# Moving the fp16 low-half split of every third tile from the Vector engine to the Tensor and Scalar engines

A Trainium2 kernel in raw Bass, reviewed for correctness before it was run.

## The reference

~~~python
import numpy as np
import jax
import jax.numpy as jnp
def _softmax(x, axis=-1):
    return jax.nn.softmax(x, axis=axis)
def _gelu(x):
    return jax.nn.gelu(x, approximate=True)
def _silu(x):
    return jax.nn.silu(x)
def _sigmoid(x):
    return jax.nn.sigmoid(x)
def _layernorm(x, axis=-1, eps=1e-5):
    m = jnp.mean(x, axis=axis, keepdims=True)
    v = jnp.var(x, axis=axis, keepdims=True)
    return (x - m) / jnp.sqrt(v + eps)
def _scatter_add(tgt, idx, src, axis=0):
    return tgt.at[idx].add(src)
def _segment_sum(src, seg, n):
    return jax.ops.segment_sum(src, seg, n)
kernel_name = 'mk_conv_preact_d2_conv_nchw16_cb7268'
def setup_inputs(seed: int = 0):
    np.random.seed(seed)
    _w = jnp.asarray
    def _rec_inputs():
        import jax
        import jax.numpy as jnp
        _gk = jax.random.key(seed)
        x = -0.0001546 + 1 * jax.random.normal(jax.random.fold_in(_gk, 1), (1, 16, 2048, 2048), jnp.float32)
        return x
    x = _rec_inputs()
    def _L0_conv_setup():
        import jax, jax.numpy as jnp
        import numpy as np
        N, C, H, W = (2, 16, 2048, 2048)
        R, S = (6, 11)
        PAD_H, PAD_W = (5, 5)
        key = jax.random.key(seed)
        k1, k2 = jax.random.split(key)
        x = jax.random.normal(k1, (N, C, H, W), dtype=jnp.float32)
        weight = jax.random.normal(k2, (C, R, S), dtype=jnp.float32) * 0.1
        return {'x': x, 'weight': weight}
    _L0_conv_all = _L0_conv_setup()
    _L0_conv_in = {k: v for k, v in _L0_conv_all.items() if k in ('weight', )}
    del _L0_conv_all
    def _L1_conv_setup():
        import jax, jax.numpy as jnp
        import numpy as np
        key = jax.random.key(seed)
        ks = jax.random.split(key, 7)
        B, H, N = (2, 16, 2048)
        DIM = 64
        qk_dots = jax.random.normal(ks[0], (B, H, N, N), dtype=jnp.float32)
        W1 = jax.random.normal(ks[1], (1, DIM), dtype=jnp.float32) / 1.0
        b1 = jnp.zeros((DIM,), dtype=jnp.float32)
        W2 = jax.random.normal(ks[2], (DIM, DIM), dtype=jnp.float32) / np.sqrt(DIM)
        b2 = jnp.zeros((DIM,), dtype=jnp.float32)
        W3 = jax.random.normal(ks[3], (DIM, H), dtype=jnp.float32) / np.sqrt(DIM)
        b3 = jnp.zeros((H,), dtype=jnp.float32)
        return {'qk_dots': qk_dots, 'W1': W1, 'b1': b1, 'W2': W2, 'b2': b2, 'W3': W3, 'b3': b3}
    _L1_conv_all = _L1_conv_setup()
    _L1_conv_in = {k: v for k, v in _L1_conv_all.items() if k in ('W1', 'b1', 'W2', 'b2', 'W3', 'b3', )}
    del _L1_conv_all
    return {
        "x": x,
        "L0_conv_weight": _L0_conv_in["weight"],
        "L1_conv_W1": _L1_conv_in["W1"],
        "L1_conv_b1": _L1_conv_in["b1"],
        "L1_conv_W2": _L1_conv_in["W2"],
        "L1_conv_b2": _L1_conv_in["b2"],
        "L1_conv_W3": _L1_conv_in["W3"],
        "L1_conv_b3": _L1_conv_in["b3"],
    }
def reference(x, L0_conv_weight, L1_conv_W1, L1_conv_b1, L1_conv_W2, L1_conv_b2, L1_conv_W3, L1_conv_b3):
    import jax
    import jax.numpy as jnp
    def _L0_conv_ref(x, weight):
        import jax, jax.numpy as jnp
        import numpy as np
        N, C, H, W = (2, 16, 2048, 2048)
        R, S = (6, 11)
        PAD_H, PAD_W = (5, 5)
        causal_mask = jnp.tril(jnp.ones((H, W), dtype=bool))
        xm = jnp.where(causal_mask, x, jnp.zeros((), x.dtype))
        y = jax.lax.conv_general_dilated(xm, weight[:, None, :, :], window_strides=(1, 1), padding=((PAD_H, R - 1 - PAD_H), (PAD_W, S - 1 - PAD_W)), dimension_numbers=('NCHW', 'OIHW', 'NCHW'), feature_group_count=C)
        return jnp.where(causal_mask, y, jnp.zeros((), y.dtype))
    def _L1_conv_ref(qk_dots, W1, b1, W2, b2, W3, b3):
        import jax, jax.numpy as jnp
        import numpy as np
        n = qk_dots.shape[-1]
        dtype = qk_dots.dtype
        pos = jnp.arange(-n + 1, n, dtype=dtype)[:, None]
        h = jax.nn.relu(pos @ W1 + b1)
        h = jax.nn.relu(h @ W2 + b2)
        table = h @ W3 + b3
        idx = jnp.arange(n)[:, None] - jnp.arange(n)[None, :] + (n - 1)
        bias = table[idx]
        bias = jnp.transpose(bias, (2, 0, 1))
        return qk_dots + bias
    def _gn(v, G=8, eps=1e-5):
        B_, C_, H_, W_ = v.shape
        g = v.reshape(B_, G, C_ // G, H_, W_)
        m = jnp.mean(g, axis=(2, 3, 4), keepdims=True)
        s = jnp.var(g, axis=(2, 3, 4), keepdims=True)
        return ((g - m) / jnp.sqrt(s + eps)).reshape(v.shape)
    def _ln_c(v, eps=1e-6):
        m = jnp.mean(v, axis=1, keepdims=True)
        s = jnp.var(v, axis=1, keepdims=True)
        return (v - m) / jnp.sqrt(s + eps)
    def _ln_t(v, eps=1e-5):
        m = jnp.mean(v, axis=-1, keepdims=True)
        s = jnp.var(v, axis=-1, keepdims=True)
        return (v - m) / jnp.sqrt(s + eps)
    def _to_tokens(v):
        B_, C_, H_, W_ = v.shape
        return v.reshape(B_, C_, H_ * W_).transpose(0, 2, 1)
    def _from_tokens(t, like):
        B_, C_, H_, W_ = like.shape
        return t.transpose(0, 2, 1).reshape(B_, C_, H_, W_)
    x = x + _L0_conv_ref(_gn(x), L0_conv_weight)
    x = x + _L1_conv_ref(_gn(x), L1_conv_W1, L1_conv_b1, L1_conv_W2, L1_conv_b2, L1_conv_W3, L1_conv_b3)
    return x
_drawn_inputs = setup_inputs
def setup_inputs(seed=0):
    import zlib
    import numpy as np
    out = dict(_drawn_inputs(seed))
    spreads = {'L1_conv_b1': (0.0, 2.0), 'L1_conv_b2': (0.0, 2.0), 'L1_conv_b3': (0.0, 2.0)}
    factors = {'x': 8.0, 'L0_conv_weight': 38.509}
    for name, (base, spread) in spreads.items():
        noise = np.random.default_rng([zlib.crc32(name.encode()), seed]).standard_normal(out[name].shape)
        drawn = base * np.exp(spread * noise) if base else spread * noise
        out[name] = jnp.asarray(drawn.astype(out[name].dtype))
    for name, factor in factors.items():
        out[name] = (out[name] * factor).astype(out[name].dtype)
    return out
~~~

## The kernel before

This version passed the check below.

Parts that the change does not touch are left out, as marked.

~~~python
import concourse.bass as bass
from concourse import mybir
from contextlib import ExitStack
def preact_conv_kernel(nc, x, wflip, w1, b1, w2, b2, w3, b3, out):
    f32, f16, bf16 = mybir.dt.float32, mybir.dt.float16, mybir.dt.bfloat16
    ALU = mybir.AluOpType
    ACT = mybir.ActivationFunctionType
    AX = mybir.AxisListType
    _, CH, HH, WW = x.shape
    _, TR, TS = wflip.shape
    DIM = w2.shape[0]
    P, K, BW = 128, 4, 512
    CPG = 2
    G = CH // CPG
    NBAND = HH // (P * K)
    XC = P // K
    NPC = 4
    TIN = NPC * XC
    PADC = TS // 2
    TOUT = TIN - PADC
    STEP = TIN - 2 * PADC
    WC = XC + TS - 1
    NE = TR + K - 1
    ROWN = CPG * HH * WW
    EPS = 1e-5
    WSCALE = 256.0
    NB3 = 3
    AHEAD = 4
    def band_tiles(b):
        return -(-(BW * (b + 1) - TOUT) // STEP) + 1
    TILES = [(c, b, t) for c in range(CPG) for b in range(NBAND) for t in range(band_tiles(b))]
    NT = len(TILES)
    NTC = NT // CPG
    MAXT = band_tiles(NBAND - 1)
    is_diag = [STEP * t + TIN > BW * b for c, b, t in TILES]
    DIAG_BEFORE = [sum(is_diag[:n]) for n in range(NT + 1)]
    ND = DIAG_BEFORE[NT]
    EDGES = [(n, BW * (b + 1) - STEP * (t + 1)) for n, (c, b, t) in enumerate(TILES)
             if b < NBAND - 1 and t == band_tiles(b) - 1 and BW * (b + 1) > STEP * (t + 1)]
    assert all(w <= XC - STEP % XC for _, w in EDGES)
    edges_before = lambda n: sum(e < n for e, _ in EDGES)
    NEDGE = len(EDGES)
    LOWER = [(c, b, q) for c in range(CPG) for b in range(NBAND) for q in range(b + 1)]
    NL = len(LOWER)
    first_tile = {blk: next(n for n, (c, b, t) in enumerate(TILES)
                            if (c, b) == blk[:2] and STEP * t + TIN > BW * blk[2]) for blk in LOWER}
    last_tile = {blk: next(n for n, (c, b, t) in enumerate(TILES)
                           if (c, b) == blk[:2] and STEP * t + TOUT >= BW * (blk[2] + 1)) for blk in LOWER}
    def units_of(c, b, q0, q1):
        odd = (q1 - q0) % 2
        return ([(c, b, q0, 1, r, 2) for r in (0, 2)] if odd else []) + [
            (c, b, q, 2, r, 1) for q in range(q0 + odd, q1, 2) for r in range(K)]
    KEPT = [u for c in range(CPG) for u in [(c, 2, 0, 1, 0, 4), (c, 2, 1, 2, 0, 2), (c, 2, 1, 2, 2, 2),
                                            (c, 3, 0, 2, 0, 2), (c, 3, 0, 2, 2, 2), (c, 3, 2, 2, 0, 2), (c, 3, 2, 2, 2, 2)]]
    STREAM = [u for c in range(CPG) for b in range(NBAND)
              for u in (units_of(c, b, 0, b + 1) if b < 2 else []) + units_of(c, b, b + 1, NBAND)]
    NU = len(STREAM)
    NR = 2 * len(KEPT)
    first_use = lambda u: first_tile[u[:3]]
    A_EARLY = [(0, b, q, 1, r, 2) for b in range(2) for q in range(b + 1) for r in (0, 2)]
    A_STREAM = [u for c in range(CPG) for b in range(NBAND)
                for u in units_of(c, b, b + 1 if c == 0 and b < 2 else 0, NBAND)]
    NA = len(A_STREAM)
    N_ENTRIES = CPG * NBAND * NBAND * K
    NAB, NUB = 4, 4
    UPPER_PER_CH = NBAND * (NBAND - 1) // 2
    LO_ENTRIES = CPG * (NBAND * NBAND - UPPER_PER_CH) * K
    BIAS_LOAD, BIAS_SHIFT = {1: 43}, {1: 46}
    U_WINDOW = ((3, 41), (47, 87))
    A_LO, A_END = -16, 73
    U_WEIGHT = lambda n: 1.8 if n < 10 else 1.5 if n > 82 else 1.0
    U_ON_DVE = lambda n, u: n > 85 or (u % 2 == 1 if n > 78 or 36 < n < 42 else u % 4 == 3)
    NEXT_BIAS_LOAD = 89
    TRANSIT_LOAD = {1: {(0, 0): 24, (1, 0): 31, (1, 1): 37}, 0: {(0, 0): 54, (1, 0): 59, (1, 1): 63}}
    EARLY_STATS = (60, 62, 65, 67, 70, 72)
    W_LOAD, W_BUILD = {1: 10, 0: 55}, {1: 20, 0: 65}
# ... lines 77 to 79 left out
    FINISH_LO = STATS2 + 1
# ... lines 81 to 83 left out
    PIECES = []
# ... lines 85 to 94 left out
    NPIECE = len(PIECES)
# ... lines 96 to 99 left out
    KEPT_LEAD = 15
# ... lines 101 to 109 left out
    def a_items(positions, s, n, do_a, do_next):
        at_start = isinstance(s, int) and s == 0 and n == 0
        now = [(s, a) for a, at in enumerate(positions) if at == n or (at_start and at < 0)]
        return (now if do_a else []) + [(s + 1, a) for a, at in enumerate(positions) if do_next and at == n - NT]
    def plan(do_a, do_b, do_c, on_dve=None):
        traffic = [0.0] * (NT + 8)
        lap = do_a and do_b and do_c
# ... lines 117 to 169 left out
    STEADY = plan(True, True, True)
    on_dve = STEADY.on_dve
    u_before = [[sum(v == d for v in on_dve[:u]) for u in range(NU + 1)] for d in (False, True)]
    N_DVE, N_POOL = u_before[1][NU], u_before[0][NU]
    xv = x.rearrange("o c (b p k) w -> (o c) b p k w", p=P, k=K)
    ov = out.rearrange("o c (b p k) w -> (o c) b p k w", p=P, k=K)
    taps_dram = nc.dram_tensor("taps_scratch", [CH * TR, XC * WC], f32, kind="Internal").ap()
    taps_v = taps_dram.rearrange("(c r) (p j) -> c p r j", r=TR, j=WC)
    NPOS = 2 * HH
    bias_dram = nc.dram_tensor("bias_scratch", [CH, NPOS], f32, kind="Internal").ap()
    VLO = -(WW - 1)
    NV = BW * (NBAND - 1) + K - 1 - VLO + 1
    ctx = ExitStack()
    with ctx:
        def sb(name, shape, dt):
            return ctx.enter_context(nc.sbuf_tensor(name, shape, dt))
        def sem(name):
            return ctx.enter_context(nc.semaphore(name))
        transit = {b: sb(f"band{b}", [P, K, BW * (b + 1)], f32) for b in (0, 1)}
        kept = {(c, b): sb(f"kept_c{c}_band{b}", [P, K, BW * (b + 1)], f32)
                for c in range(CPG) for b in (2, 3)}
        def slot(c, b):
            return transit[b] if b < 2 else kept[(c, b)]
        bias = sb("bias", [P, NV], f32)
        abuf = sb("abuf", [P, NAB, 2, BW], f32)
        ubuf = sb("ubuf", [P, NUB, 2, BW], f32)
        xn = sb("xn", [P, NB3, NPC, K, XC], f32)
        XT = sb("XT", [P, NB3, 2, NPC, P + 2], f16)
        halo = sb("halo", [P, MAXT, 2, NPC, 2], f16)
        wstage = sb("wstage", [P, NE, WC], f32)
        wsplit = sb("wsplit", [P, CPG, 2, NE, WC], f16)
        MLO = -STEP * (band_tiles(0) - 1) - (TIN - 1)
        MW = 728
        mask = sb("mask", [P, MW], bf16)
        ident = sb("ident", [P, P], f32)
        entries = sb("entries", [P, N_ENTRIES, 6], f32)
        nxt = sb("nxt", [P, 3], f32)
        normp = sb("normp", [P, 2], f32)
        cur = sb("cur", [P, 4], f32)
        outp = sb("outp", [P, 2], f32)
        wback = sb("wback", [P, CPG], f32)
        def col(t, i):
            return t[:, i:i + 1]
        wsc = sb("wsc", [P, CH, 2], f32)
        sums = sb("sums", [P, NT], f32)
        squares = sb("squares", [P, NPIECE], f32)
        t1 = sb("t1", [P, 16], f32)
        t2 = sb("t2", [P, 16], f32)
        small = sb("small", [DIM, 8], f32)
        w2s = sb("w2s", [DIM, DIM], f32)
        w3s = sb("w3s", [DIM, CH], f32)
        psT = [ctx.enter_context(nc.psum_tensor(f"psT{i}", [P, NPC, P], f32)) for i in range(NB3)]
        psY = [ctx.enter_context(nc.psum_tensor(f"psY{i}", [P, K, TIN], f32)) for i in range(NB3)]
        total = ctx.enter_context(nc.psum_tensor("total", [P, BW], f32))
        ones = sb("ones", [P, P], f32)
        junk = ctx.enter_context(nc.psum_tensor("junk", [P, BW], f32))
        def flat(t):
# ... lines 227 to 266 left out
        w_loaded = sem("w_loaded")
        w_built = sem("w_built")
        w_hi_built = sem("w_hi_built")
        wback_ready = sem("wback_ready")
        diag_normed = sem("diag_normed")
        xn_ready = sem("xn_ready")
        transposed = sem("transposed")
        hi_ready = sem("hi_ready")
        lo_ready = sem("lo_ready")
        halo_zeroed = sem("halo_zeroed")
        halo_in = sem("halo_in")
        halo_out = sem("halo_out")
        edge_copied = sem("edge_copied")
        convolved = sem("convolved")
        conv_masked = sem("conv_masked")
        evicted = sem("evicted")
        pieces_done = sem("pieces_done")
        tiles_summed = sem("tiles_summed")
        squares_read = sem("squares_read")
# ... lines 286 to 294 left out
        def chan(g, c):
            return CPG * g + c
        def wait(eng, s, value):
            if not isinstance(value, int) or value > 0:
                eng.wait_ge(s, value)
        def wait_alone(eng, s, value):
            if not isinstance(value, int) or value > 0:
                eng.wait_ge(s, value)
                eng.nop(nofuse=True)
        def part(t, u, r=0, rows=None):
            c, b, q, nq, r0, nr = u
            return t[:, r0 + r:r0 + (r + rows if rows else nr), BW * q:BW * (q + nq)]
        def unit_of(t, i, u):
            return t[:, i, :, :].rearrange("p h w -> p (h w)").rearrange("p (r w) -> p r w", r=u[5])
        BIAS_KEPT = 1 - BW - VLO
        def bias_at(u, r=0, rows=None):
            c, b, q, nq, r0, nr = u
            start = r0 + r + BW * b - BW * q - VLO
            full = bias[:, :]
            return bass.AP(full.tensor, start, [[full.ap[0][0], P], [1, rows or nr], [-1, BW * nq]])
        def out_columns(b, t):
            return (0 if t == 0 else PADC), min(TOUT, BW * (b + 1) - STEP * t)
        def mask_at(b, t, c0, c1):
            start = BW * b - STEP * t - c0 - MLO
            full = mask[:, :]
            return bass.AP(full.tensor, start, [[full.ap[0][0], P], [1, K], [-1, c1 - c0]])
        block = ctx.enter_context(nc.Block())
        def stages(eng, stage):
            stage(0, True, False, False, True)
            stage(1, True, True, False, True)
            with eng.Fori(2, G - 1) as s:
                stage(s, True, True, True, True)
            stage(G - 1, True, True, True, False)
            stage(G, False, True, True, False)
            stage(G + 1, False, False, True, False)
        @block.sync
        def _(sp):
# ... lines 332 to 342 left out
            sp.dma_start(bass.AP(taps_dram.tensor, 0, [[XC * WC, CH * TR], [WC + 1, XC], [1, TS]]),
                         bass.AP(wflip.tensor, 0, [[TS, CH * TR], [0, XC], [1, TS]])).then_inc(taps_stored, 16)
            def stage(s, do_a, do_b, do_c, do_next):
                p, ga, gb, gc = plan(do_a, do_b, do_c, on_dve), s, s - 1, s - 2
                if isinstance(s, int) and s == 1:
# ... lines 348 to 351 left out
                for n in range(NT):
# ... lines 353 to 379 left out
                    if do_b:
# ... lines 381 to 384 left out
                        if n == NEXT_BIAS_LOAD:
                            load_bias(gb, 0)
            def load_kept(g, blk, h):
                c, b = blk[:2]
# ... lines 389 to 396 left out
                        i = LOWER.index((1 - c, b, q))
                        wait_alone(sp, pieces_done, NPIECE * (g - 1 + c) + piece_end[i] if c or not isinstance(g, int) or g else 0)
                        sp.dma_start(transit[b][:, :, BW * q:BW * (q + 1)],
                                     xv[chan(g, c), b][:, :, BW * q:BW * (q + 1)]
                                     ).then_inc(x_loaded[(c, b, q)], 16)
            def load_taps(g, c):
                sp.wait_ge(taps_stored, 16)
                wait_alone(sp, w_built, chan(g, c))
                if isinstance(g, int) and g == 0 and c == 0:
                    sp.wait_ge(const_ready, 7)
                for k in range(K):
                    sp.dma_start(wstage[XC * k:XC * (k + 1), k:k + TR, :], taps_v[chan(g, c)]
                                 ).then_inc(w_loaded, 16)
            def load_bias(g, c):
                wait_alone(sp, kept_done, g * NR + c * (NR // 2))
                for done, of in ((u_added, u_before[0]), (u_finished, u_before[1])):
                    wait_alone(sp, done, g * of[NU] + c * of[NU // 2])
                row = bias_dram[bass.ds(chan(g, c), 1), :]
                src = bass.AP(row.tensor, row.offset, [[K, P], [1, NV]])
                sp.dma_start(bias[:, :], src).then_inc(bias_loaded, 16)
            stages(sp, stage)
        @block.scalar
        def _(act):
            act.wait_ge(small_loaded, 96)
            act.wait_ge(pos_ready, 1)
            act.wait_ge(const_ready, 7)
            nc.scalar.activation(h1, pos_in, ACT.Relu, bias=small[:, 1:2], scale=small[:, 0:1]).then_inc(h1_ready, 1)
            for j in range(NPOS // BW):
                cols = slice(j * BW, (j + 1) * BW)
                act.wait_ge(mlp2_done, j + 1)
                nc.scalar.activation(h2[:, cols], psT[j % 2][0:DIM, :, :].rearrange("p a b -> p (a b)"),
                                     ACT.Relu, bias=small[:, 2:3]).then_inc(h2_ready, 1)
                act.wait_ge(mlp3_done, j + 1)
                nc.scalar.activation(table[:, cols], psY[j % 2][0:CH, :, :].rearrange("p a b -> p (a b)"),
                                     ACT.Identity, bias=small[0:CH, 3:4]).then_inc(table_ready, 1)
            def norm(g, n):
                c, b, t = TILES[n]
                N = NT * g + n
                for q in range(b + 1):
                    if first_tile[(c, b, q)] == n:
                        if b < 2:
                            act.wait_ge(x_loaded[(c, b, q)], 16 * (chan(g, c) + 1))
                        for blk in KEPT:
                            if blk[:3] == (c, b, q):
                                act.wait_ge(kept_loaded[blk], 32 * (g + 1))
                wait(act, transposed, N - NB3 + 1)
                if n > 0 and is_diag[n - 1] and not is_diag[n]:
                    act.wait_ge(xn_ready, N)
# ... lines 445 to 454 left out
            def split_hi(g, n):
                N = NT * g + n
                act.wait_ge(transposed, N + 1)
                wait(act, convolved, N - NB3 + 1)
                wait(act, halo_out, N - NB3 + 1)
                for e, _ in EDGES:
                    if n == e + NB3:
                        act.wait_ge(edge_copied, 16 * K * (NEDGE * g + edges_before(n)))
                nc.scalar.copy(XT[:, n % NB3, 0, :, 2:P + 2], psT[n % NB3][:, :, :]).then_inc(hi_ready, 1)
            def copy_edge(g, n, w):
                c, b, t = TILES[n]
                act.wait_ge(lo_ready, NT * g + n + 1)
                act.wait_ge(halo_zeroed, chan(g, c) + 1)
                piece_i, col = divmod(STEP, XC)
                for k in range(K):
                    act.dma_start(halo[XC * k:XC * k + w, t + 1, :, 0, :],
                                  XT[XC * k + col:XC * k + col + w, n % NB3, :, piece_i, P:P + 2]
                                  ).then_inc(edge_copied, 16)
            def piece(g, j):
                _, i, r, nr, c0, c1, done = PIECES[j]
                c, b, q = LOWER[i]
                act.wait_ge(evicted, NT * g + done + 1)
                if j == 0:
                    act.wait_ge(cur_ready, 2 * g + 2)
                    wait(act, squares_read, g)
                wait(act, pieces_done, NPIECE * g + j)
                nc.scalar.activation(junk[:, 0:nr * (c1 - c0)].rearrange("p (r c) -> p r c", r=nr),
                                     slot(c, b)[:, r:r + nr, BW * q + c0:BW * q + c1], ACT.Square,
# ... lines 483 to 508 left out
                act.dma_start(part(ov[chan(g, c), b], STREAM[u]), unit_of(ubuf, u % NUB, STREAM[u])
                              ).then_inc(u_stored[u % NUB], 16)
            def stage(s, do_a, do_b, do_c, do_next):
                p, ga, gb, gc = plan(do_a, do_b, do_c, on_dve), s, s - 1, s - 2
                for n in range(NT):
                    if do_c:
                        for j in range(NPIECE):
                            if PIECES[j][0] == NT + n:
                                piece(gc, j)
                    if n + 2 < NT:
                        if do_b:
                            split_hi(gb, n + 2)
                    elif do_a:
                        split_hi(ga, n + 2 - NT)
                    if n + AHEAD < NT:
                        if do_b:
                            norm(gb, n + AHEAD)
                    elif do_a:
                        if n + AHEAD == NT:
                            act.wait_ge(gn1_ready, 2 * ga + 2)
                        norm(ga, n + AHEAD - NT)
                    if do_b:
                        for e, w in EDGES:
                            if e == n:
                                copy_edge(gb, e, w)
                        for j in range(NPIECE):
                            if PIECES[j][0] == n:
                                piece(gb, j)
                        for i, at in spill_pos.items():
                            if at == n:
# ... lines 539 to 568 left out
        def _(dve):
# ... lines 570 to 576 left out
            nc.vector.scalar_tensor_tensor(out=hiw, in0=low, scalar=-1.0, in1=hiw, op0=ALU.mult,
                                           op1=ALU.max).then_inc(scale_chain, 1)
            dve.wait_ge(scale_chain, 3)
            nc.vector.tensor_scalar(low, hiw, 1e-30, None, ALU.max).then_inc(scale_chain, 1)
            dve.wait_ge(scale_chain, 4)
            nc.vector.tensor_scalar(wsc[:, :, 1], low, 1.0 / WSCALE, None, ALU.mult).then_inc(scale_chain, 1)
            dve.wait_ge(scale_chain, 5)
            nc.vector.reciprocal(wsc[:, :, 0], wsc[:, :, 1]).then_inc(scale_chain, 1)
            def split_lo(g, n):
                N = NT * g + n
                dve.wait_ge(hi_ready, N + 1)
                nc.vector.tensor_tensor(XT[:, n % NB3, 1, :, 2:P + 2], psT[n % NB3][:, :, :],
                                        XT[:, n % NB3, 0, :, 2:P + 2], ALU.subtract).then_inc(lo_ready, 1)
            def evict(g, n):
                c, b, t = TILES[n]
                N = NT * g + n
                c0, c1 = out_columns(b, t)
                y = psY[n % NB3][:, :, c0:c1]
                xs = slot(c, b)[:, :, STEP * t + c0:STEP * t + c1]
                dve.wait_ge(convolved, N + 1)
                if n % NTC == 0:
                    dve.wait_ge(wback_ready, chan(g, c) + 1)
                if is_diag[n]:
# ... lines 600 to 614 left out
            def stream_stats(g, a):
                uses = (NA - a % NAB + NAB - 1) // NAB
                if a == 0:
                    wait(dve, s1_chain, 11 * g - 8)
                dve.wait_ge(a_loaded[a % NAB], 16 * (g * uses + a // NAB + 1))
                take_stats(A_STREAM[a], lambda q, r: abuf[:, a % NAB, q + r, :]).then_inc(a_done, 1)
            def early_stats(g, i):
# ... lines 622 to 624 left out
                take_stats(A_EARLY[i], lambda q, r: transit[b][:, r0 + r, BW * (q0 + q):BW * (q0 + q + 1)]
                           ).then_inc(early_done, 1)
            def inv_root(v, t, chain, base, root, g):
                dve.wait_ge(root, 2 * g + 2)
                nc.vector.reciprocal(t[:, 7:8], t[:, 6:7]).then_inc(chain, 1)
                dve.wait_ge(chain, base + 1)
                nc.vector.scalar_tensor_tensor(out=t[:, 8:9], in0=t[:, 7:8], scalar=t[:, 5:6], in1=t[:, 6:7],
                                               op0=ALU.mult, op1=ALU.add).then_inc(chain, 1)
                dve.wait_ge(chain, base + 2)
                nc.vector.tensor_scalar(t[:, 8:9], t[:, 8:9], 0.5, None, ALU.mult).then_inc(chain, 1)
                dve.wait_ge(chain, base + 3)
                nc.vector.reciprocal(t[:, 9:10], t[:, 8:9]).then_inc(chain, 1)
                dve.wait_ge(chain, base + 4)
            L1 = 11
            def stats1(g, part):
# ... lines 640 to 647 left out
                elif part == 1:
                    dve.wait_ge(s1_summed, 2 * g + 1)
                    nc.vector.tensor_scalar(col(nxt, 0), total[:, 0:1], 1.0 / P, None, ALU.mult).then_inc(s1_chain, 1)
                    dve.wait_ge(s1_chain, base + 4)
                    nc.vector.tensor_tensor(t1[:, 10:11], t1[:, 0:1], col(nxt, 0), ALU.subtract
                                            ).then_inc(s1_chain, 1)
                    dve.wait_ge(s1_chain, base + 5)
                    nc.vector.scalar_tensor_tensor(out=t1[:, 3:4], in0=t1[:, 10:11], scalar=t1[:, 10:11],
                                                   in1=t1[:, 1:2], op0=ALU.mult, op1=ALU.add).then_inc(s1_chain, 1)
# ... lines 657 to 660 left out
                else:
                    inv_root(g, t1, s1_chain, base + 6, s1_root, g)
                    nc.vector.scalar_tensor_tensor(out=t1[:, 11:12], in0=t1[:, 9:10], scalar=-1.0, in1=col(nxt, 0),
                                                   op0=ALU.mult, op1=ALU.mult).then_inc(s1_chain, 1)
                    dve.wait_ge(s1_chain, base + 11)
            def hand_over_norm(ga, gb):
                if gb is not None:
                    dve.wait_ge(diag_normed, ND * (gb + 1))
                nc.vector.tensor_copy(normp[:, 0:1], t1[:, 9:10]).then_inc(gn1_ready, 1)
                nc.vector.tensor_copy(normp[:, 1:2], t1[:, 11:12]).then_inc(gn1_ready, 1)
            def hand_over_sums(g):
                nc.vector.tensor_copy(cur[:, 0:3], nxt[:, :]).then_inc(cur_ready, 1)
                nc.vector.tensor_scalar(col(cur, 3), col(nxt, 0), -1.0, None, ALU.mult).then_inc(cur_ready, 1)
            NUP = float(CPG * UPPER_PER_CH * K * BW)
            L2 = 13
# ... lines 676 to 678 left out
            def stats2(g, part):
                base = g * L2
                def link(i, ins):
                    ins.then_inc(s2_chain, 1)
                    dve.wait_ge(s2_chain, base + i)
                if part == 0:
                    dve.wait_ge(pieces_done, NPIECE * (g + 1))
# ... lines 686 to 704 left out
                else:
                    wait(dve, u_scaled, N_POOL * g)
                    inv_root(g, t2, s2_chain, base + 8, s2_root, g)
                    link(13, nc.vector.tensor_scalar(col(outp, 0), t2[:, 9:10], 1.0, None, ALU.add))
# ... lines 709 to 714 left out
            def build_weights(g, c):
                sc = wsc[:, bass.ds(chan(g, c), 1), 0]
                dve.wait_ge(w_loaded, 16 * K * (chan(g, c) + 1))
                wait(dve, convolved, NT * g if c else NT * (g - 1) + NTC)
                if isinstance(g, int) and g == 0 and c == 0:
                    dve.wait_ge(scale_chain, 6)
# ... lines 721 to 737 left out
            def finish_stream(g, u):
# ... lines 739 to 742 left out
                nc.vector.scalar_tensor_tensor(out=v, in0=v, scalar=col(outp, 0), in1=bias_at(STREAM[u]),
                                               op0=ALU.mult, op1=ALU.add).then_inc(u_finished, 1)
            def stage(s, do_a, do_b, do_c, do_next):
                p, ga, gb, gc = plan(do_a, do_b, do_c, on_dve), s, s - 1, s - 2
                for n in range(NT):
# ... lines 748 to 776 left out
                    if do_a:
# ... lines 778 to 784 left out
                        if n == HAND_OVER_NORM:
                            hand_over_norm(ga, gb if do_b else None)
                    if do_b and n == W_BUILD[1]:
                        build_weights(gb, 1)
            stages(dve, stage)
        @block.gpsimd
        def _(pool):
            nc.gpsimd.iota(pos_in, pattern=[[1, NPOS]], base=-(HH - 1), channel_multiplier=0,
                           allow_small_or_imprecise_dtypes=True).then_inc(pos_ready, 1)
            nc.gpsimd.memset(mask[:, :], 1.0).then_inc(const_ready, 1)
            nc.gpsimd.memset(ident[:, :], 0.0).then_inc(const_ready, 1)
            nc.gpsimd.memset(xn[:, :, :, :, :], 0.0).then_inc(const_ready, 1)
            nc.gpsimd.memset(wstage[:, :, :], 0.0).then_inc(const_ready, 1)
            nc.gpsimd.memset(ones[:, :], 1.0).then_inc(const_ready, 1)
            pool.wait_ge(const_ready, 5)
            nc.gpsimd.affine_select(out=mask[:, :], in_=mask[:, :], pattern=[[1, MW]], compare_op=ALU.is_ge,
                                    fill=0.0, base=MLO, channel_multiplier=K).then_inc(const_ready, 1)
            nc.gpsimd.affine_select(out=ident[:, :], in_=ident[:, :], pattern=[[-1, P]], compare_op=ALU.not_equal,
                                    fill=1.0, base=0, channel_multiplier=1).then_inc(const_ready, 1)
            pool.wait_ge(const_ready, 7)
            def mask_tile(g, n):
                c, b, t = TILES[n]
                pool.wait_ge(diag_normed, ND * g + DIAG_BEFORE[n] + 1)
                v = xn[:, n % NB3, :, :, :]
                m = mask_at(b, t, 0, TIN)
                m = bass.AP(m.tensor, m.offset, [m.ap[0], [-XC, NPC], [1, K], [-1, XC]])
                nc.gpsimd.tensor_tensor(v, v, m, ALU.mult).then_inc(xn_ready, 1)
            def halo_from(g, n):
                c, b, t = TILES[n]
                N = NT * g + n
                if n % NTC == 0:
                    wait_alone(pool, halo_out, N)
                    nc.gpsimd.memset(halo[:, :, :, :, :], 0.0).then_inc(halo_zeroed, 1)
                    wait_alone(pool, halo_zeroed, chan(g, c) + 1)
                wait_alone(pool, convolved, N - NB3 + 1)
                for e, _ in EDGES:
                    if n > e and (c, t) == (TILES[e][0], TILES[e][2] + 1):
                        wait_alone(pool, edge_copied, 16 * K * (NEDGE * g + edges_before(n)))
                nc.gpsimd.tensor_copy(XT[:, n % NB3, :, :, 0:2], halo[:, t, :, :, :]).then_inc(halo_in, 1)
            def halo_to(g, n):
                c, b, t = TILES[n]
                N = NT * g + n
                wait_alone(pool, halo_in, N + 1)
                wait_alone(pool, lo_ready, N + 1)
                nc.gpsimd.tensor_copy(halo[:, t, :, :, :], XT[:, n % NB3, :, :, P:P + 2]).then_inc(halo_out, 1)
            def add_bias(g, u):
                c = STREAM[u][0]
                if u_before[0][u] == u_before[0][c * (NU // CPG)]:
                    wait_alone(pool, bias_shifted, chan(g, c) + 1)
                    wait_alone(pool, bias_kept_shifted, g + 1)
                pool.wait_ge(u_scaled, N_POOL * g + u_before[0][u] + 1)
                v = unit_of(ubuf, u % NUB, STREAM[u])
                nc.gpsimd.tensor_tensor(v, v, bias_at(STREAM[u]), ALU.add).then_inc(u_added, 1)
            def stage(s, do_a, do_b, do_c, do_next):
                p, ga, gb, gc = plan(do_a, do_b, do_c, on_dve), s, s - 1, s - 2
                for n in range(NT):
                    if n + AHEAD < NT:
                        if do_b and is_diag[n + AHEAD]:
                            mask_tile(gb, n + AHEAD)
                    elif do_a and is_diag[n + AHEAD - NT]:
                        mask_tile(ga, n + AHEAD - NT)
                    if n + 1 < NT:
                        if do_b:
                            halo_to(gb, n + 1)
                    elif do_a:
# ... lines 850 to 855 left out
                    if do_c:
                        for u in range(NU):
                            if p.u[u] == n and not on_dve[u]:
                                add_bias(gc, u)
            stages(pool, stage)
        @block.tensor
        def _(pe):
            pe.wait_ge(small_loaded, 96)
            pe.wait_ge(h1_ready, 1)
            for j in range(NPOS // BW):
                cols = slice(j * BW, (j + 1) * BW)
                if j >= 2:
                    pe.wait_ge(h2_ready, j - 1)
                nc.tensor.matmul(psT[j % 2][0:DIM, :, :].rearrange("p a b -> p (a b)"), w2s[:, :], h1[:, cols],
                                 start=True, stop=True).then_inc(mlp2_done, 1)
                pe.wait_ge(h2_ready, j + 1)
                if j >= 2:
                    pe.wait_ge(table_ready, j - 1)
                nc.tensor.matmul(psY[j % 2][0:CH, :, :].rearrange("p a b -> p (a b)"), w3s[:, :], h2[:, cols],
                                 start=True, stop=True).then_inc(mlp3_done, 1)
            pe.wait_ge(table_ready, 8)
            pe.wait_ge(const_ready, 7)
            def transpose(N, m):
                wait(pe, lo_ready, N - NB3 + 1)
                pe.wait_ge(xn_ready, N + 1)
                for i in range(NPC):
                    last = nc.tensor.transpose(psT[m][:, i, :], xn[:, m, i, :, :].rearrange("p k c -> p (k c)"), ident[:, :])
                last.then_inc(transposed, 1)
            def convolve(N, m, c):
                pe.wait_ge(lo_ready, N + 1)
                pe.wait_ge(halo_in, N + 1)
                wait(pe, evicted, N - NB3 + 1)
                products = [(i, sh, xp, wp) for i in range(NPC) for sh in range(3)
                            for xp, wp in ((0, 0), (0, 1), (1, 0))]
                for j, (i, sh, xp, wp) in enumerate(products):
                    lo_c = max(0, PADC - XC * i)
                    hi_c = min(WC, TOUT + PADC - XC * i)
                    rows = min(K, NE - K * sh)
                    o = XC * i - PADC
                    last = nc.tensor.matmul(psY[m][:, 0:rows, o + lo_c:o + hi_c],
                                            XT[:, m, xp, i, 2 - sh:2 - sh + P],
                                            wsplit[:, c, wp, K * sh:K * sh + rows, lo_c:hi_c],
                                            start=(j == 0), stop=(j == len(products) - 1), skip_group_check=True)
                last.then_inc(convolved, 1)
            def triple(N, c, ahead=NB3, results_of=None):
                for i in range(NB3):
                    if i < ahead:
                        transpose(N + i + 2, (i + 2) % NB3)
                    if i == 0 and results_of is not None:
                        sum_results(results_of)
                    convolve(N + i, i, c)
            def sum_means(g):
                pe.wait_ge(s1_chain, 11 * g + 3)
                nc.tensor.matmul(total[:, 0:1], ones[:, :], t1[:, 0:1], start=True, stop=True).then_inc(s1_summed, 1)
            def sum_variances(g):
                pe.wait_ge(s1_chain, 11 * g + 6)
                nc.tensor.matmul(total[:, 1:2], ones[:, :], t1[:, 3:4], start=True, stop=True).then_inc(s1_summed, 1)
            def sum_results(g):
                pe.wait_ge(s2_chain, 13 * g + 4)
                nc.tensor.matmul(total[:, 2:4], ones[:, :], t2[:, 0:2], start=True, stop=True).then_inc(s2_summed, 1)
            def group(g, before, after):
                first = NT * g
                pe.wait_ge(w_built, chan(g, 0) + 1)
                triple(first, 0, results_of=g - 1 if before else None)
                with pe.Fori(1, NTC // NB3) as j:
                    triple(first + NB3 * j, 0)
                pe.wait_ge(w_built, chan(g, 1) + 1)
                triple(first + NTC, 1)
                with pe.Fori(NTC // NB3 + 1, SUM1[0] if after else 2 * NTC // NB3 - 1) as j:
                    triple(first + NB3 * j, 1)
                if after:
                    triple(first + NB3 * SUM1[0], 1)
                    sum_means(g + 1)
                    triple(first + NB3 * SUM1[1], 1)
                    sum_variances(g + 1)
                    with pe.Fori(SUM1[1] + 1, 2 * NTC // NB3 - 1) as j:
                        triple(first + NB3 * j, 1)
            sum_means(0)
            sum_variances(0)
            transpose(0, 0)
            transpose(1, 1)
            group(0, False, True)
            with pe.Fori(1, G - 1) as g:
                triple(NT * g - NB3, 1)
                group(g, True, True)
            triple(NT * (G - 1) - NB3, 1)
            group(G - 1, True, False)
            triple(NT * G - NB3, 1, 1)
            sum_results(G - 1)
_INS = ["x", "w", "w1", "b1", "w2", "b2", "w3", "b3"]
def kernel(x, L0_conv_weight, L1_conv_W1, L1_conv_b1, L1_conv_W2, L1_conv_b2, L1_conv_W3, L1_conv_b3):
    import numpy as _np
    import concourse.bacc as _bacc
    from concourse import mybir as _mybir
    from concourse.bass_utils import run_bass_kernel_spmd as _run
    nc = _bacc.Bacc("TRN2", target_bir_lowering=False, num_devices=1)
    values = [x, _np.asarray(L0_conv_weight)[:, ::-1, ::-1], L1_conv_W1, L1_conv_b1, L1_conv_W2, L1_conv_b2,
              L1_conv_W3, L1_conv_b3]
    arrays, args = {}, []
    for name, v in zip(_INS, values):
        a = _np.ascontiguousarray(v)
        arrays[f"in_{name}"] = a
        args.append(nc.dram_tensor(f"in_{name}", a.shape, _mybir.dt.from_np(a.dtype), kind="ExternalInput").ap())
    out = nc.dram_tensor("out_0", x.shape, _mybir.dt.float32, kind="ExternalOutput").ap()
    preact_conv_kernel(nc, *args, out)
    r = _run(nc, [arrays], core_ids=[0])
    return r.results[0]["out_0"]
~~~

## The change

The change takes load off the Vector engine. For one tile in three it no longer subtracts the fp16 high half from the transposed fp32 tile itself. Instead the Tensor engine multiplies the high half by a constant negative identity and adds the product onto the transposed tile still in PSUM, and the Scalar engine copies the remainder out as the fp16 low half. Two new semaphores and a per-triple counting helper, `lo_done`, replace the single low-half count for every consumer.

~~~diff
--- before.py
+++ after.py
@@ -24,8 +24,9 @@
     ROWN = CPG * HH * WW
     EPS = 1e-5
     WSCALE = 256.0
     NB3 = 3
+    ON_ACT = 1
     AHEAD = 4
     def band_tiles(b):
         return -(-(BW * (b + 1) - TOUT) // STEP) + 1
     TILES = [(c, b, t) for c in range(CPG) for b in range(NBAND) for t in range(band_tiles(b))]
@@ -201,8 +202,9 @@
         MLO = -STEP * (band_tiles(0) - 1) - (TIN - 1)
         MW = 728
         mask = sb("mask", [P, MW], bf16)
         ident = sb("ident", [P, P], f32)
+        minus = sb("minus", [P, P], f16)
         entries = sb("entries", [P, N_ENTRIES, 6], f32)
         nxt = sb("nxt", [P, 3], f32)
         normp = sb("normp", [P, 2], f32)
         cur = sb("cur", [P, 4], f32)
@@ -272,8 +274,10 @@
         xn_ready = sem("xn_ready")
         transposed = sem("transposed")
         hi_ready = sem("hi_ready")
         lo_ready = sem("lo_ready")
+        lo_left = sem("lo_left")
+        lo_act_ready = sem("lo_act_ready")
         halo_zeroed = sem("halo_zeroed")
         halo_in = sem("halo_in")
         halo_out = sem("halo_out")
         edge_copied = sem("edge_copied")
@@ -317,8 +321,12 @@
         def mask_at(b, t, c0, c1):
             start = BW * b - STEP * t - c0 - MLO
             full = mask[:, :]
             return bass.AP(full.tensor, start, [[full.ap[0][0], P], [1, K], [-1, c1 - c0]])
+        def lo_done(J, i):
+            return (lo_act_ready, J + 1) if i == ON_ACT else (lo_ready, 2 * J + (1 if i == 0 else 2))
+        def lo_done_of(g, n):
+            return lo_done(NT // NB3 * g + n // NB3, n % NB3)
         block = ctx.enter_context(nc.Block())
         def stages(eng, stage):
             stage(0, True, False, False, True)
             stage(1, True, True, False, True)
@@ -402,9 +410,9 @@
             def load_taps(g, c):
                 sp.wait_ge(taps_stored, 16)
                 wait_alone(sp, w_built, chan(g, c))
                 if isinstance(g, int) and g == 0 and c == 0:
-                    sp.wait_ge(const_ready, 7)
+                    sp.wait_ge(const_ready, 9)
                 for k in range(K):
                     sp.dma_start(wstage[XC * k:XC * (k + 1), k:k + TR, :], taps_v[chan(g, c)]
                                  ).then_inc(w_loaded, 16)
             def load_bias(g, c):
@@ -418,9 +426,9 @@
         @block.scalar
         def _(act):
             act.wait_ge(small_loaded, 96)
             act.wait_ge(pos_ready, 1)
-            act.wait_ge(const_ready, 7)
+            act.wait_ge(const_ready, 9)
             nc.scalar.activation(h1, pos_in, ACT.Relu, bias=small[:, 1:2], scale=small[:, 0:1]).then_inc(h1_ready, 1)
             for j in range(NPOS // BW):
                 cols = slice(j * BW, (j + 1) * BW)
                 act.wait_ge(mlp2_done, j + 1)
@@ -460,11 +468,16 @@
                 for e, _ in EDGES:
                     if n == e + NB3:
                         act.wait_ge(edge_copied, 16 * K * (NEDGE * g + edges_before(n)))
                 nc.scalar.copy(XT[:, n % NB3, 0, :, 2:P + 2], psT[n % NB3][:, :, :]).then_inc(hi_ready, 1)
+            def write_lo(g, n):
+                if n % NB3 != ON_ACT:
+                    return
+                act.wait_ge(lo_left, NT // NB3 * g + n // NB3 + 1)
+                nc.scalar.copy(XT[:, n % NB3, 1, :, 2:P + 2], psT[n % NB3][:, :, :]).then_inc(lo_act_ready, 1)
             def copy_edge(g, n, w):
                 c, b, t = TILES[n]
-                act.wait_ge(lo_ready, NT * g + n + 1)
+                act.wait_ge(*lo_done_of(g, n))
                 act.wait_ge(halo_zeroed, chan(g, c) + 1)
                 piece_i, col = divmod(STEP, XC)
                 for k in range(K):
                     act.dma_start(halo[XC * k:XC * k + w, t + 1, :, 0, :],
@@ -514,8 +527,11 @@
                     if do_c:
                         for j in range(NPIECE):
                             if PIECES[j][0] == NT + n:
                                 piece(gc, j)
+                    if n + 1 < NT:
+                        if do_b:
+                            write_lo(gb, n + 1)
                     if n + 2 < NT:
                         if do_b:
                             split_hi(gb, n + 2)
                     elif do_a:
@@ -582,8 +598,10 @@
             nc.vector.tensor_scalar(wsc[:, :, 1], low, 1.0 / WSCALE, None, ALU.mult).then_inc(scale_chain, 1)
             dve.wait_ge(scale_chain, 5)
             nc.vector.reciprocal(wsc[:, :, 0], wsc[:, :, 1]).then_inc(scale_chain, 1)
             def split_lo(g, n):
+                if n % NB3 == ON_ACT:
+                    return
                 N = NT * g + n
                 dve.wait_ge(hi_ready, N + 1)
                 nc.vector.tensor_tensor(XT[:, n % NB3, 1, :, 2:P + 2], psT[n % NB3][:, :, :],
                                         XT[:, n % NB3, 0, :, 2:P + 2], ALU.subtract).then_inc(lo_ready, 1)
@@ -792,17 +810,20 @@
             nc.gpsimd.iota(pos_in, pattern=[[1, NPOS]], base=-(HH - 1), channel_multiplier=0,
                            allow_small_or_imprecise_dtypes=True).then_inc(pos_ready, 1)
             nc.gpsimd.memset(mask[:, :], 1.0).then_inc(const_ready, 1)
             nc.gpsimd.memset(ident[:, :], 0.0).then_inc(const_ready, 1)
+            nc.gpsimd.memset(minus[:, :], 0.0).then_inc(const_ready, 1)
             nc.gpsimd.memset(xn[:, :, :, :, :], 0.0).then_inc(const_ready, 1)
             nc.gpsimd.memset(wstage[:, :, :], 0.0).then_inc(const_ready, 1)
             nc.gpsimd.memset(ones[:, :], 1.0).then_inc(const_ready, 1)
-            pool.wait_ge(const_ready, 5)
+            pool.wait_ge(const_ready, 6)
             nc.gpsimd.affine_select(out=mask[:, :], in_=mask[:, :], pattern=[[1, MW]], compare_op=ALU.is_ge,
                                     fill=0.0, base=MLO, channel_multiplier=K).then_inc(const_ready, 1)
             nc.gpsimd.affine_select(out=ident[:, :], in_=ident[:, :], pattern=[[-1, P]], compare_op=ALU.not_equal,
                                     fill=1.0, base=0, channel_multiplier=1).then_inc(const_ready, 1)
-            pool.wait_ge(const_ready, 7)
+            nc.gpsimd.affine_select(out=minus[:, :], in_=minus[:, :], pattern=[[-1, P]], compare_op=ALU.not_equal,
+                                    fill=-1.0, base=0, channel_multiplier=1).then_inc(const_ready, 1)
+            pool.wait_ge(const_ready, 9)
             def mask_tile(g, n):
                 c, b, t = TILES[n]
                 pool.wait_ge(diag_normed, ND * g + DIAG_BEFORE[n] + 1)
                 v = xn[:, n % NB3, :, :, :]
@@ -824,9 +845,9 @@
             def halo_to(g, n):
                 c, b, t = TILES[n]
                 N = NT * g + n
                 wait_alone(pool, halo_in, N + 1)
-                wait_alone(pool, lo_ready, N + 1)
+                wait_alone(pool, *lo_done_of(g, n))
                 nc.gpsimd.tensor_copy(halo[:, t, :, :, :], XT[:, n % NB3, :, :, P:P + 2]).then_inc(halo_out, 1)
             def add_bias(g, u):
                 c = STREAM[u][0]
                 if u_before[0][u] == u_before[0][c * (NU // CPG)]:
@@ -873,17 +894,21 @@
                     pe.wait_ge(table_ready, j - 1)
                 nc.tensor.matmul(psY[j % 2][0:CH, :, :].rearrange("p a b -> p (a b)"), w3s[:, :], h2[:, cols],
                                  start=True, stop=True).then_inc(mlp3_done, 1)
             pe.wait_ge(table_ready, 8)
-            pe.wait_ge(const_ready, 7)
-            def transpose(N, m):
-                wait(pe, lo_ready, N - NB3 + 1)
+            pe.wait_ge(const_ready, 9)
+            def transpose(N, J, m):
+                wait(pe, *lo_done(J - 1, m))
                 pe.wait_ge(xn_ready, N + 1)
                 for i in range(NPC):
                     last = nc.tensor.transpose(psT[m][:, i, :], xn[:, m, i, :, :].rearrange("p k c -> p (k c)"), ident[:, :])
                 last.then_inc(transposed, 1)
-            def convolve(N, m, c):
-                pe.wait_ge(lo_ready, N + 1)
+            def take_off_hi(N, m):
+                pe.wait_ge(hi_ready, N + 1)
+                nc.tensor.matmul(psT[m][:, :, :], minus[:, :], XT[:, m, 0, :, 2:P + 2], start=False, stop=True,
+                                 skip_group_check=True).then_inc(lo_left, 1)
+            def convolve(N, J, m, c):
+                pe.wait_ge(*lo_done(J, m))
                 pe.wait_ge(halo_in, N + 1)
                 wait(pe, evicted, N - NB3 + 1)
                 products = [(i, sh, xp, wp) for i in range(NPC) for sh in range(3)
                             for xp, wp in ((0, 0), (0, 1), (1, 0))]
@@ -896,15 +921,18 @@
                                             XT[:, m, xp, i, 2 - sh:2 - sh + P],
                                             wsplit[:, c, wp, K * sh:K * sh + rows, lo_c:hi_c],
                                             start=(j == 0), stop=(j == len(products) - 1), skip_group_check=True)
                 last.then_inc(convolved, 1)
-            def triple(N, c, ahead=NB3, results_of=None):
+            def triple(N, J, c, ahead=NB3, results_of=None):
                 for i in range(NB3):
+                    m = (i + 2) % NB3
                     if i < ahead:
-                        transpose(N + i + 2, (i + 2) % NB3)
+                        transpose(N + i + 2, J if i == 0 else J + 1, m)
                     if i == 0 and results_of is not None:
                         sum_results(results_of)
-                    convolve(N + i, i, c)
+                    convolve(N + i, J, i, c)
+                    if i < ahead and m == ON_ACT:
+                        take_off_hi(N + i + 2, m)
             def sum_means(g):
                 pe.wait_ge(s1_chain, 11 * g + 3)
                 nc.tensor.matmul(total[:, 0:1], ones[:, :], t1[:, 0:1], start=True, stop=True).then_inc(s1_summed, 1)
             def sum_variances(g):
@@ -913,35 +941,36 @@
             def sum_results(g):
                 pe.wait_ge(s2_chain, 13 * g + 4)
                 nc.tensor.matmul(total[:, 2:4], ones[:, :], t2[:, 0:2], start=True, stop=True).then_inc(s2_summed, 1)
             def group(g, before, after):
-                first = NT * g
+                first, third = NT * g, NT // NB3 * g
                 pe.wait_ge(w_built, chan(g, 0) + 1)
-                triple(first, 0, results_of=g - 1 if before else None)
+                triple(first, third, 0, results_of=g - 1 if before else None)
                 with pe.Fori(1, NTC // NB3) as j:
-                    triple(first + NB3 * j, 0)
+                    triple(first + NB3 * j, third + j, 0)
                 pe.wait_ge(w_built, chan(g, 1) + 1)
-                triple(first + NTC, 1)
+                triple(first + NTC, third + NTC // NB3, 1)
                 with pe.Fori(NTC // NB3 + 1, SUM1[0] if after else 2 * NTC // NB3 - 1) as j:
-                    triple(first + NB3 * j, 1)
+                    triple(first + NB3 * j, third + j, 1)
                 if after:
-                    triple(first + NB3 * SUM1[0], 1)
+                    triple(first + NB3 * SUM1[0], third + SUM1[0], 1)
                     sum_means(g + 1)
-                    triple(first + NB3 * SUM1[1], 1)
+                    triple(first + NB3 * SUM1[1], third + SUM1[1], 1)
                     sum_variances(g + 1)
                     with pe.Fori(SUM1[1] + 1, 2 * NTC // NB3 - 1) as j:
-                        triple(first + NB3 * j, 1)
+                        triple(first + NB3 * j, third + j, 1)
             sum_means(0)
             sum_variances(0)
-            transpose(0, 0)
-            transpose(1, 1)
+            transpose(0, 0, 0)
+            transpose(1, 0, 1)
+            take_off_hi(1, 1)
             group(0, False, True)
             with pe.Fori(1, G - 1) as g:
-                triple(NT * g - NB3, 1)
+                triple(NT * g - NB3, NT // NB3 * g - 1, 1)
                 group(g, True, True)
-            triple(NT * (G - 1) - NB3, 1)
+            triple(NT * (G - 1) - NB3, NT // NB3 * (G - 1) - 1, 1)
             group(G - 1, True, False)
-            triple(NT * G - NB3, 1, 1)
+            triple(NT * G - NB3, NT // NB3 * G - 1, 1, 1)
             sum_results(G - 1)
 _INS = ["x", "w", "w1", "b1", "w2", "b2", "w3", "b3"]
 def kernel(x, L0_conv_weight, L1_conv_W1, L1_conv_b1, L1_conv_W2, L1_conv_b2, L1_conv_W3, L1_conv_b3):
     import numpy as _np
~~~

## The check

The check is the build for the chip, then a run in the instruction-level simulator with its race detector on. The run must end, and the outputs must be finite and agree with the reference within bounds. The ways it can end:

A. it passes
B. a data race: two accesses to the same memory (SBUF, PSUM or DRAM) that nothing orders, a PSUM bank conflict among them
C. a semaphore race: a wait that different increments can meet, or an increment or clear that is not ordered with a wait and can change what the wait sees
D. deadlock or hang: instructions wait on each other for ever, whether the build finds the cycle, the simulator stops, or the run times out
E. NaN or inf turns up in an output or on the way
F. wrong values: finite, but they differ from the reference by more than the check allows
G. a read of memory that was never written or still holds another tile's data, or an access out of bounds
H. the build refuses the kernel: no space, an operand or instruction that the hardware rules do not allow, or a check of the builder such as low-precision accumulation
I. the chip stops the program with an error

## The review, before the run

**Tile and triple counts (safe).** `band_tiles` gives 5, 9, 13 and 18, so NTC = 45 and NT = 90, both multiples of 3. `n % NB3` therefore agrees with the global slot. The Vector engine raises `lo_ready` twice per triple, so 2J+1 (slot 0) and 2J+2 (slot 2) are right, and `lo_act_ready` reaches J+1. With J = 0, `lo_done(J - 1, m)` gives -1, 0 and 0, which `wait` skips.

**`lo_left` (safe).** There is one `take_off_hi(1, 1)` up front and one per triple, except the last triple with `ahead=1`. That makes 240, matching 30 `write_lo` calls in each of 8 groups. Tile 0 is never `ON_ACT`, so `n + 1 < NT` with `do_b` covers all of them.

**Order on `psT[1]` (safe).**
- The transposes wait for the previous `lo_act_ready`.
- The high copy waits for `transposed`.
- `take_off_hi` waits `hi_ready, N + 1`.
- `write_lo` waits `lo_left`.
- The Vector engine no longer touches this bank.

**Order on `XT` slot 1 (safe).** `split_hi` has already waited for `convolved` and `halo_out` on the engine that later writes the low half. `convolve`, `halo_to` and `copy_edge` all use the new count.

**Deadlock (none found).** For n % 3 == 0 the Tensor engine runs transpose(n+1), convolve(n-1), take_off_hi(n+1), transpose(n+2), convolve(n). The Scalar engine runs `split_hi(n+1)` at step n-1, then `write_lo(n+1)` and `split_hi(n+2)` at step n. Each wait points backwards. At group ends, the high half of the next group's tile 1 is made at n = 89, before it is needed.

**Constants and space (safe).** Six memsets and three selects give 9, and the visible waits were raised to match. `minus` adds 256 bytes per partition. The visible buffers total about 206 KiB of the roughly 208 KiB usable, which is tight but fits.

**Shapes and dtypes (safe).** Both operands of the new matmul are fp16, with 512 fp32 output columns in one bank. Multiplying by -1 is exact.

**Least trusted: the accumulation in `take_off_hi`.** The tile arrives through four separate calls, `nc.tensor.transpose(psT[m][:, i, :], ...)`, all in one 2 KiB bank. No start flag is passed, so each presumably opens its own group, as a standalone transpose does.

The Trainium skill, "PSUM — Partial Sum Buffer", says a group-opening write clears the written-bits of the whole bank in the quadrants it touches, while leaving the data. An fp32 transpose then sets bits only on its own columns. After i = 3, only columns 384–511 have their bits set. Columns 0–383 hold good data with clear bits.

The next matmul is `start=False`, so it adds where the bit is set and overwrites where it is clear. Piece 3 becomes x − hi, as intended. Pieces 0, 1 and 2 become −hi. `skip_group_check=True` removes the check that might have objected.

The Scalar engine then stores −hi as the low half of three pieces in four. `convolve` sums hi·w_hi + hi·w_lo + lo·w_hi. With lo = −hi this collapses to hi·w_lo, close to zero. The convolution all but vanishes for those input columns in a third of the tiles.

With weights of spread about 3.85 over 66 taps and normalised inputs, the lost term is around 30, against an x of spread 8. No tolerance would hide that. Every value stays finite and every access is ordered, so the fault would first show in the comparison.

The original code was immune because nothing accumulated onto the transposes. `convolve` is correct because only `j == 0` carries `start`, so its later matmuls rely on bits cleared once. The new matmul needs the opposite: all 512 columns set. Clearing only on transpose i = 0 would provide that.

The remaining doubt is whether the transpose builder really sets the clearing flag, and whether unshown lines still use the old `lo_ready` count.

Chances: A 15%, B 4%, C 2%, D 4%, E 1%, F 69%, G 1%, H 4%, I 0%.

Forecast: F

## The result

The version gave wrong values.

~~~text
output 0 (1, 16, 2048, 2048): relative error 2.551e-02 (under 2e-2 is asked for); farthest at (0, 3, 1828, 1258): 3.9251952171325684 for 205.08596801757812
~~~

## Why

The fault lies between `transpose` and the new `take_off_hi`. `transpose` fills one 2 KiB bank with four calls, `nc.tensor.transpose(psT[m][:, i, :], ...)`, and passes no start flag. `take_off_hi` then issues one matmul over the whole bank with `start=False`, expecting to add −hi to all 512 columns.

The Trainium skill, "PSUM — Partial Sum Buffer", says that a write with the clearing flag clears the written-bits of the whole bank in the quadrants it touches and keeps the data. A later matmul without the flag adds where a bit is set and overwrites where it is clear. If each transpose carries the flag, only the 128 columns of i = 3 still have their bits at the end. Pieces 0 to 2 then hold x with clear bits and are overwritten with −hi.

`write_lo` copies that into `XT[:, n % NB3, 1, ...]`. `convolve` sums hi·w_hi + hi·w_lo + lo·w_hi, and with lo = −hi only hi·w_lo is left. If w_lo is the rounding residue of the weights (that code is left out), the convolution almost vanishes.

The reported point agrees:
- Channel 3 is group 1, c = 1. Row 1828 is in band 3, since 1828 // 512 = 3.
- Tile t = 10 starts at column 118·10 = 1180 and writes columns 1185 to 1302, so column 1258 is offset 78 in it.
- Its number is n = 45 + 5 + 9 + 13 + 10 = 82, and 82 % 3 = 1, which is `ON_ACT`.
- Offset 78 uses inputs 73 to 83, all inside piece 2 (64 to 95).

The values are 3.93 and 205.09, about 201 apart. With weights of spread 3.85 over 66 taps and normalised inputs, the convolution has a spread near 31. That is about 6.5 such spreads: far out in the tail even for millions of outputs, and easier to reach in a channel whose weights run larger than average. An fp16 rounding residue could not be that large.

`halo_to` also carries the wrong low halves of an `ON_ACT` tile into the first rows of the next band, whatever slot the receiving tile uses. `copy_edge` does not: `EDGES` holds only tiles 26 and 71, both in slot 2, whose low halves the Vector engine still makes.

No repair is shown. The smallest one, not run, is to clear the bank once per tile: the transpose of i = 0 keeps the clearing flag, and i = 1 to 3 are issued without it. Those three find clear bits, overwrite, and set their own, so all 512 columns are set when `take_off_hi` adds. This would cure the cause. Whether `nc.tensor.transpose` takes such a flag is not shown. If it does not, slot `ON_ACT` could use `nc.tensor.matmul` against `ident` with `start=(i == 0)`, also not run. That holds only if an fp32 matmul by the identity passes x unrounded, because the low half is a small residue; nothing shown states it.

The semaphores `lo_left` and `lo_act_ready`, `lo_done`, the counts of 9 and the `minus` constant have nothing to do with the fault.

The evidence does not settle whether piece 3 came out right. A matmul that overwrote all four pieces could give the same worst point. How the relative error is formed is not shown either.

## On a chip

Yes, it would do harm: the Trainium skill's PSUM page reports, as measured on trn2, that a clearing write drops the bits of the whole bank and that a later matmul without the flag overwrites there with no error. The chip would return the same kind of wrong result silently, provided the built transposes carry that flag, which the code does not print.

## The review in hindsight

The review was right. The deciding step was following the written-bits through four writes into one bank: "After i = 3, only columns 384–511 have their bits set." It then pushed the overwritten values through the three products to "this collapses to hi·w_lo". The reported point lies in a tile of slot 1 and in piece 2, one of the places where that argument puts the error.

One claim was too strong: "No tolerance would hide that." The error came out at 2.551e-02 against a limit of 2e-2, a narrow miss. The review set the lost term of about 30 against "an x of spread 8" and left out the position bias that the second layer adds. The reference feeds `pos` up to ±2047 through the small network, so the outputs can be far larger than x, and a relative measure shrinks accordingly. Had it weighed this, the forecast would have been the same with less certainty about the margin.

Its stated doubt, whether the transpose builder sets the clearing flag, was fair and is still not answered by a printed line.

## What to carry to other kernels

When a change starts accumulating onto PSUM data that earlier code only overwrote, list every write into that bank and track the written-bits column by column, because a clearing write drops the bits of the whole bank in its quadrants and not only those of its own columns. As far as these bits go, several outputs packed into one bank do no harm until something adds to them. A switch such as `skip_group_check=True` is a place to do that count by hand. A large local error can come out as a small relative one when another term dominates the output, so a narrow miss does not mean a rounding fault.
